# Two-layer decoder: windowed self-attention, cross-attention with feed-forward, final cross-attention

A Trainium2 kernel in raw Bass, and a series of changes to it. Each change is traced through the code, then its result is given.

The kernel runs 24 units, three stages of eight batches: windowed self-attention, cross-attention with a feed-forward part, and a last cross-attention with RMS normalisation. Each entry of `STEPS` mixes work of neighbouring units, and strings such as `SECOND_STEP` give the order of items that the engines follow. The tensor engine fills a two-entry PSUM ring emptied by the scalar engine and a three-entry ring emptied by the vector engine, counted by `act_filled`/`act_emptied` and `dve_filled`/`dve_emptied`. Gpsimd splits queries, keys and maxima into bf16 parts and does the normalisations, while sync moves inputs, parts and outputs. Engines run freely, and the explicit semaphore waits alone order them.

## The inputs

The reference program's inputs, by name, type and shape:

~~~text
x: float32 [8, 256, 128]
ctx_1024: float32 [8, 512, 128]
mask_BxS2_bf1: bool [8, 512]
L0_xattn_swq: float32 [128, 128]
L0_xattn_sbq: float32 [128]
L0_xattn_swk: float32 [128, 128]
L0_xattn_sbk: float32 [128]
L0_xattn_swv: float32 [128, 128]
L0_xattn_sbv: float32 [128]
L0_xattn_swo: float32 [128, 128]
L0_xattn_sbo: float32 [128]
L0_xattn_cwq: float32 [128, 128]
L0_xattn_cbq: float32 [128]
L0_xattn_cwk: float32 [128, 128]
L0_xattn_cbk: float32 [128]
L0_xattn_cwv: float32 [128, 128]
L0_xattn_cbv: float32 [128]
L0_xattn_cwo: float32 [128, 128]
L0_xattn_cbo: float32 [128]
L0_xattn_w1: float32 [128, 512]
L0_xattn_b1: float32 [512]
L0_xattn_w2: float32 [512, 128]
L0_xattn_b2: float32 [128]
L0_xattn_g1: float32 [128]
L0_xattn_be1: float32 [128]
L0_xattn_g2: float32 [128]
L0_xattn_be2: float32 [128]
L0_xattn_g3: float32 [128]
L0_xattn_be3: float32 [128]
L1_xattn_Wq: float32 [128, 128]
L1_xattn_Wk: float32 [128, 128]
L1_xattn_Wv: float32 [128, 128]
L1_xattn_Wo: float32 [128, 128]
L1_xattn_g_q: float32 [128]
L1_xattn_g_c: float32 [128]
L1_xattn_g_out: float32 [128]
~~~

## The kernel

This version passes the check below. Parts that the changes do not touch are left out, as marked.

~~~python
from contextlib import ExitStack
import numpy as np
import concourse.bass as bass
from concourse import mybir
ALU = mybir.AluOpType
ACT = mybir.ActivationFunctionType
AX = mybir.AxisListType
F32 = mybir.dt.float32
BF16 = mybir.dt.bfloat16
U8 = mybir.dt.uint8
U32 = mybir.dt.uint32
B, LQ, LK, D, H, FF, WIN = 8, 256, 512, 128, 16, 512, 64
DH = D // H
P = 128
QT = LQ // P
CT_N = LK // P
BLK = WIN
NBLK = LQ // BLK
PAD = BLK
SCALE = float(DH) ** -0.5
NEG = -1.0e30
CAP = 1.0e20
TINY = 1.0e-30
LN_EPS, RMS_EPS = 1e-5, 1e-6
QUADS = H // 4
PAIRS = (3, 2, 1)
NG = sum(PAIRS)
HALF = P // 2
LOCAL = H // 2
ROW_X = DH * NG
ROW_0 = ROW_X + 3
ROW_M = HALF - 3
STACKS = 3
KEYS = (LQ, LK, LK)
TILES = (QUADS, H, H)
MAXT = (QT * QUADS, QT * H, QT * H)
UNITS = 3 * B
class Unit:
    def __init__(self, index):
        self.index = index
        self.stage, self.batch = divmod(index, B)
        self.parity, self.stack = index % 2, index % STACKS
def unit(index):
    return Unit(index) if 0 <= index < UNITS else None
ACT_SMALL = ("XC", "Q", "K", "V", "A", "T", "H")
DVE_SMALL = ("B", "M0", "M1", "D", "O", "F")
FIRST_STEP = "XC Q K"
SECOND_STEP = "XC Q K X X V M0 X X B"
SELF = "S XC B3 S raw Q M1 K X D P0 X A S P1 X M0 O S X V P2"
LAST_SELF = ("X S XC X B3 X S raw Q X M1 D X P0 X K X S A X X P1 X S X M0 X O X X V X P2 X")
CROSS_FFN = ("X S XC X S B3 X S raw Q X S K M1 X H P0a X S D X P0b F X S X S A P1a X S sq0 O X S P1b X S V sq1 X S "
             "M0 P2a X S T sq2 X S P2b X S S P3a S")
CROSS = ("X S XC X S B3 X S raw Q X S K M1 X S P0a X S D X S P0b X S A P1a X S O X S P1b X S V sq0 X S M0 P2a "
         "X S sq1 X S P2b X S T sq2 X S P3a")
LAST_STEP = "B3 raw D A O"
ALL = (0, 1, 2, 3)
SQUARES_OF = {"sq0": (0, 1), "sq1": (2, 3), "sq2": (4, 5)}
class Step:
    def __init__(self, i):
        self.i = i
        self.main, self.nxt, self.n, self.ahead = unit(i), unit(i + 1), unit(i + 2), unit(i + 3)
        self.far = unit(i + 4)
        self.before, self.old = unit(i - 1), unit(i - 2)
        self.ffn, self.ffn_old = (u if u is not None and u.stage == 1 else None for u in (unit(i - 2), unit(i - 3)))
        self.items = [item for item in self.all_items() if item[1] is not None]
    def order(self):
        if self.i < 0:
            return FIRST_STEP if self.i == -2 else SECOND_STEP
        if self.main is None:
            return LAST_STEP
        if self.main.stage == 0:
            return SELF if self.nxt.stage == 0 else LAST_SELF
        return CROSS_FFN if self.ffn_old is not None else CROSS
# ... lines 74 to 106 left out
STEPS = [Step(i) for i in range(-2, UNITS + 1)]
# ... lines 108 to 121 left out
ACT_AT, DVE_AT = ring_places()
ACT_RING, DVE_RING = 2, 3
def values_before(u, quad=0, chunk=0):
    done = sum(4 if i < B else 8 for i in range(u.index))
    return done + (quad if u.stage == 0 else 2 * quad + chunk // 2)
def values_after(u):
    return values_before(u) + (4 if u.stage == 0 else 8)
STACK_LOADS = 16 * 4
def mask_loads(u):
    return 32 * ((u.index - u.stack) // STACKS - (2 * B + (u.stack - 2 * B) % STACKS - u.stack) // STACKS + 1)
def two_layer_kernel(nc, a, out):
    with ExitStack() as ctx:
        def sb(name, shape, dt=F32):
            return ctx.enter_context(nc.sbuf_tensor(name, shape, dt))
        def sem(name):
            return ctx.enter_context(nc.semaphore(name))
        aps = ctx.enter_context(nc.psum_tensor("aps", [P, ACT_RING, 1024], F32))
        dps = ctx.enter_context(nc.psum_tensor("dps", [P, DVE_RING, 512], F32))
        pv = ctx.enter_context(nc.psum_tensor("pv", [P, 512], F32))
# ... lines 141 to 168 left out
            def __init__(self, name):
                self.y, self.z, self.zg = (sb(name + end, [P, QT, D]) for end in ("_y", "_z", "_zg"))
                self.bst, self.bag = sb(name + "_bst", [P, QT, 6]), sb(name + "_bag", [P, QT, 2])
                self.sq, self.ysum = sb(name + "_sq", [P, D]), sb(name + "_ysum", [P, QT])
                self.ms, self.rs = sb(name + "_ms", [P, QT]), sb(name + "_rs", [P, QT])
                self.summed, self.stats = sem(name + "_summed"), sem(name + "_stats")
                self.root, self.normed, self.scaled = sem(name + "_root"), sem(name + "_normed"), sem(name + "_scaled")
# ... lines 176 to 195 left out
        bet = [rows[:, 7 + i, :] for i in range(3)]
        kmu = sb("kmu", [B, LK], U8)
        kmask = sb("kmask", [B, LK], BF16)
        qd = nc.dram_tensor("q_parts", [P, NG, LQ], BF16).ap()
        kd = nc.dram_tensor("k_parts", [P, NG, LK], BF16).ap()
        kmd = nc.dram_tensor("key_mask_rows", [B, LK], BF16).ap()
        qd_rows = qd.rearrange("(h d) g q -> (d g) h q", d=DH)
        kd_rows = kd.rearrange("(h d) g q -> (d g) h q", d=DH)
        x_first, win_loaded, first_loaded = sem("x_first"), sem("win_loaded"), sem("first_loaded")
        masks_loaded, ffn_loaded = sem("masks_loaded"), sem("ffn_loaded")
        consts_loaded, x_loaded = sem("consts_loaded"), sem("x_loaded")
        stack_zeroed = [sem(f"stack_zeroed{i}") for i in range(STACKS)]
        stack_rows = [sem(f"stack_rows{i}") for i in range(STACKS)]
        mask_rows = [sem(f"mask_rows{i}") for i in range(STACKS)]
        zeros_loaded = [sem(f"zeros_loaded{i}") for i in range(STACKS)]
        mask_loaded, mask_made, mask_stored = sem("mask_loaded"), sem("mask_made"), sem("mask_stored")
        zero_set, pads_set, values_set, power_set = sem("zero_set"), sem("pads_set"), sem("values_set"), sem("power_set")
        split_set = sem("split_set")
        qk_weights, v_weights, bias_cols, bias_made = (sem("qk_weights"), sem("v_weights"), sem("bias_cols"),
                                                       sem("bias_made"))
# ... lines 216 to 218 left out
        dve_filled, dve_emptied = sem("dve_filled"), sem("dve_emptied")
        q_steps, k_steps = sem("q_steps"), sem("k_steps")
        q_stored, k_stored = sem("q_stored"), sem("k_stored")
        stacks_loaded = sem("stacks_loaded")
        m_steps = [sem("m_steps0"), sem("m_steps1")]
        mrows_loaded = [sem("mrows_loaded0"), sem("mrows_loaded1")]
        pv_done, raw_copied = sem("pv_done"), sem("raw_copied")
        den_steps = sem("den_steps")
        xb_ready, x_ready, x2_steps = sem("xb_ready"), sem("x_ready"), sem("x2_steps")
        out_stored = sem("out_stored")
        waits_passed = sem("waits_passed")
        SQUARES = QT + CT_N
        def alone(eng):
            eng.sem_inc(waits_passed, 1)
        def rows_in(g, first, last):
            return slice(HALF * g + first, HALF * g + last)
        def halves(t):
            return t.rearrange("p t (g l) -> p t g l", g=2)
        def by_halves(weights):
            return weights.rearrange("p (a b e) -> p b a e", b=2, e=2 * DH)
        def as_halves(weights):
            return weights.rearrange("p (b a e) -> p b a e", b=2, a=QUADS)
        def ctx_loads(u):
            return 16 * ((u.index - B) // 2 + 1)
        def in_cross(u):
            return u.index - B
        def in_last(u):
            return u.index - 2 * B
# ... lines 247 to 261 left out
        def copy_rows(eng, i):
            for g in range(2):
                eng.dma_start(kst[i][rows_in(g, ROW_X, HALF), :, :], kst[0][rows_in(g, ROW_X, HALF), :, :]
                              ).then_inc(stack_rows[i], 16)
                eng.dma_start(qst[i][rows_in(g, ROW_X, ROW_0), :, :], qst[0][rows_in(g, ROW_X, ROW_0), :, :]
                              ).then_inc(stack_rows[i], 16)
        block = ctx.enter_context(nc.Block())
        def const_loads():
            yield wo[:, :, :], a["w_out"]
            yield rows[:, :, :], a["vectors"].rearrange("(o v) d -> o v d", o=1).to_broadcast([P, 10, D])
            yield pick[:, :], a["c_pick"]
        FIRST = 16 * 3
        CONSTS = 16 * len(list(const_loads()))
        STACK_ROWS = (16 * 10, 16 * 4, 16 * 4)
        @block.sync
        def _(sp):
            sp.dma_start(xs[:, 0:2, :, :], a["x"][0:2].rearrange("b (t p) d -> p b t d", p=P)).then_inc(x_first, 16)
            sp.dma_start(ident[:, :], a["c_ident"]).then_inc(x_first, 16)
            sp.dma_start(win[:, :, :], a["w_in"]).then_inc(win_loaded, 16)
            for g in range(2):
                sp.dma_start(qk_cols[rows_in(g, 0, HALF), :],
                             a["columns"][:, 0:4].rearrange("(a b e) n -> a b e n", b=2, e=2 * DH)[:, g, :, :]
                             ).then_inc(first_loaded, 16)
            sp.dma_start(cols[:, :], a["columns"]).then_inc(first_loaded, 16)
            sp.wait_ge(stack_zeroed[0], 2)
            load_rows(sp)
            def load_context(u):
                if u.index >= B + 2:
                    if u.stage == 1 or u.index - 2 < 2 * B:
                        sp.wait_ge(act_filled, ACT_AT["XC", u.index - 2] + 1)
                    else:
                        sp.wait_ge(inputs_normed, in_last(u) - 1)
                sp.dma_start(cin[u.parity][:, :, :], a["ctx_1024"][u.batch].rearrange("(t p) d -> p t d", p=P)
                             ).then_inc(ctx_loaded[u.parity], 16)
            def store_q(n):
                if n.index > 0:
                    sp.wait_ge(stacks_loaded, STACK_LOADS * n.index)
                sp.wait_ge(q_steps, 3 * n.index + 3)
                at = 0
                for count in PAIRS:
                    sp.dma_start(qd[:, at:at + count, :], qs[:, 0:count, :]).then_inc(q_stored, 16)
                    at += count
# ... lines 304 to 323 left out
            def load_stacks(n):
                nk = KEYS[n.stage]
                col = PAD if n.stage == 0 else 0
                k, q = kst[n.stack], qst[n.stack]
                if n.index < STACKS:
                    sp.wait_ge(stack_rows[n.stack], STACK_ROWS[n.stack])
                sp.wait_ge(q_stored, 48 * n.index + 48)
                for g in range(2):
                    sp.dma_start(q[rows_in(g, 0, ROW_X), :, :], qd_rows[:, LOCAL * g:LOCAL * g + LOCAL, :]
                                 ).then_inc(stacks_loaded, 16)
                sp.wait_ge(k_stored, 48 * n.index + 48)
                for g in range(2):
                    sp.dma_start(k[rows_in(g, 0, ROW_X), :, col:col + nk],
                                 kd_rows[:, LOCAL * g:LOCAL * g + LOCAL, 0:nk]).then_inc(stacks_loaded, 16)
            def store_out(u):
                sp.wait_ge(attn_norm.scaled, u.index + 1)
                sp.dma_start(out[u.batch].rearrange("(t p) d -> p t d", p=P), attn_norm.zg[:, :, :]
                             ).then_inc(out_stored, 16)
            def load_maxima(u, half):
                mine = slice(LOCAL // 2 * half, LOCAL // 2 * half + LOCAL // 2)
                sp.wait_ge(dve_emptied, DVE_AT[f"M{half}", u.index] + 1)
                for g in range(2):
                    sp.dma_start(qst[u.stack][rows_in(g, ROW_M, HALF), mine, :], mT[half][12 * g:12 * g + 12, :]
                                 ).then_inc(mrows_loaded[half], 16)
            for s in STEPS:
                if s.i == -1:
                    for i in range(1, STACKS):
                        sp.wait_ge(stack_zeroed[i], 2)
                        copy_rows(sp, i)
                    sp.dma_start(xs[:, 2:B, :, :], a["x"][2:B].rearrange("b (t p) d -> p b t d", p=P)
                                 ).then_inc(x_loaded, 16)
                if s.i == 0:
                    sp.dma_start(w1[:, :], a["L0_xattn_w1"]).then_inc(ffn_loaded, 16)
                    sp.dma_start(w2[:, :, :], a["L0_xattn_w2"].rearrange("(f p) d -> p f d", p=P)
                                 ).then_inc(ffn_loaded, 16)
                    sp.dma_start(kmu[:, :], a["mask_BxS2_bf1"]).then_inc(mask_loaded, 16)
                if s.i == 2:
                    sp.wait_ge(mask_made, 1)
                    sp.dma_start(kmd, kmask[:, :]).then_inc(mask_stored, 16)
                if s.main is not None:
                    load_maxima(s.main, 1)
                if s.far is not None and s.far.stage > 0:
                    load_context(s.far)
                if s.n is not None:
# ... lines 368 to 372 left out
                early = s.i == -2 or s.i >= B
                if s.n is not None and early:
                    load_stacks(s.n)
                if s.nxt is not None:
                    load_maxima(s.nxt, 0)
                if s.n is not None and not early:
                    load_stacks(s.n)
                if s.old is not None and s.old.stage == 2:
                    store_out(s.old)
            store_out(unit(UNITS - 1))
            sp.wait_ge(out_stored, 16 * B)
        @block.tensor
        def _(pe):
            pe.wait_ge(x_first, 32)
            def act_entry(*key):
                at = ACT_AT[key]
                if at >= ACT_RING:
                    pe.wait_ge(act_emptied, at - ACT_RING + 1)
                return aps[:, at % ACT_RING, :]
            def dve_entry(*key):
                at = DVE_AT[key]
                if at >= DVE_RING:
                    pe.wait_ge(dve_emptied, at - DVE_RING + 1)
                return dps[:, at % DVE_RING, :]
            def one_hot(g):
                return identb[rows_in(g, 0, HALF), HALF * g:HALF * g + BLK]
# ... lines 399 to 427 left out
            def max_scores(u, n):
                if n == 0:
# ... lines 430 to 434 left out
                    if u.index == 0:
                        pe.wait_ge(masks_loaded, 32)
                    if u.stage == 1 and u.batch < STACKS:
                        pe.wait_ge(zeros_loaded[u.stack], 32)
# ... lines 439 to 484 left out
            def act_small(name, u):
# ... lines 486 to 488 left out
                if name == "XC":
# ... lines 490 to 495 left out
                        pe.wait_ge(x_loaded, 16)
                    for t in range(QT):
                        src = xn[:, t, :] if s == 2 else xs[:, u.batch, t, :]
                        mm = nc.tensor.transpose(dst[:, t * P:(t + 1) * P], src, ident[:, :])
                    if s > 0:
                        for t in range(CT_N):
                            src = cn[:, t, :] if s == 2 else cin[u.parity][:, t, :]
                            mm = nc.tensor.transpose(dst[:, LQ + t * P:LQ + (t + 1) * P], src, ident[:, :])
                elif name == "Q":
                    pe.wait_ge(act_emptied, ACT_AT["XC", u.index] + 1)
                    if u.batch == 0:
                        pe.wait_ge(qk_weights, 2 * s + 1)
                    mm = nc.tensor.matmul(dst[:, 0:LQ], w[f"q{s}"], x[:, PAD:], start=True, stop=True)
                elif name == "K":
                    pe.wait_ge(act_emptied, ACT_AT["XC", u.index] + 1)
                    if u.batch == 0:
                        pe.wait_ge(qk_weights, 2 * s + 2)
                    mm = nc.tensor.matmul(dst[:, 0:KEYS[s]], w[f"k{s}"], x[:, PAD:] if s == 0 else ct,
                                          start=True, stop=True)
                elif name == "V":
                    if u.index == 0:
                        pe.wait_ge(win_loaded, 16)
                        pe.wait_ge(pads_set, 2)
                    if u.batch == 0 and s == 2:
                        pe.wait_ge(v_weights, 1)
                    pe.wait_ge(act_emptied, ACT_AT["XC", u.index] + 1)
                    for c in range(4):
                        src = x[:, c * BLK:c * BLK + P] if s == 0 else ct[:, c * P:(c + 1) * P]
                        mm = nc.tensor.matmul(dst[:, c * P:(c + 1) * P], src, w[f"v{s}"], start=True, stop=True)
                elif name == "A":
                    pe.wait_ge(dve_emptied, DVE_AT["D", u.index] + 1)
                    for t in range(QT):
                        mm = nc.tensor.transpose(dst[:, t * P:(t + 1) * P], att[:, t, :], ident[:, :])
                elif name == "T":
                    pe.wait_ge(x2_steps, 2 * in_cross(u) + 1)
                    for t in range(QT):
                        mm = nc.tensor.transpose(dst[:, t * P:(t + 1) * P], x2[:, t, :], ident[:, :])
                elif name == "H":
                    pe.wait_ge(act_emptied, ACT_AT["T", u.index] + 1)
                    if u.batch == 0:
                        pe.wait_ge(ffn_loaded, 32)
                    for f in range(FF // P):
                        mm = nc.tensor.matmul(dst[:, f * LQ:(f + 1) * LQ], w1[:, f * P:(f + 1) * P], x2T[:, :],
                                              start=True, stop=True)
                mm.then_inc(act_filled, 1)
            def dve_small(name, u):
                dst = dve_entry(name, u.index)
                s = u.stage
                if name == "B":
                    pe.wait_ge(consts_loaded, CONSTS)
                    pe.wait_ge(bias_cols, 2)
                    for k in range(2):
                        mm = nc.tensor.matmul(dst[:, k * D:(k + 1) * D], bvb[:, k, :], wo[:, k, :],
                                              start=True, stop=True)
                elif name == "D":
                    pe.wait_ge(raw_copied, u.index + 1)
                    for t in range(QT):
                        for r in range(2):
                            at = (2 * t + r) * 72
# ... lines 555 to 586 left out
        @block.scalar
        def _(act):
            act.dma_start(identb[:, :], a["c_identb"]).then_inc(masks_loaded, 16)
            act.dma_start(band[:, :], a["c_mask_q"][:, 1, :]).then_inc(masks_loaded, 16)
            act.wait_ge(power_set, 1)
            nc.scalar.copy(spare[:, :], minushalf[:, :])
            for dst, src in const_loads():
                act.dma_start(dst, src).then_inc(consts_loaded, 16)
            def entry(*key):
                act.wait_ge(act_filled, ACT_AT[key] + 1)
                return aps[:, ACT_AT[key] % ACT_RING, :]
            def exponentials(u, t):
                src = entry("S", u.index, t)
                quad, part = (t, 0) if u.stage == 0 else (t // 4, t % 4)
                if part % 2 == 0 and u.index > 0:
                    old = unit(u.index - 1)
                    act.wait_ge(pv_done, values_before(old, quad, 0 if old.stage == 0 else 2 if u.stage == 0 else part) + 1)
                nc.scalar.activation(probs[:, quad, part * 1024:(part + 1) * 1024], src, ACT.Exp, scale=SCALE
                                     ).then_inc(act_emptied, 1)
            def take(name, u):
                s = u.stage
                src = entry(name, u.index)
                if name == "XC":
                    n = LQ if s == 0 else LQ + LK
                    nc.scalar.copy(xc[u.parity][:, PAD:PAD + n], src[:, 0:n]).then_inc(act_emptied, 1)
                elif name in ("Q", "K"):
                    n = LQ if name == "Q" else KEYS[s]
                    dst, parts, steps, stored = (qf, qs, q_steps, q_stored) if name == "Q" else (kf, ks, k_steps, k_stored)
                    if u.index == 0:
                        act.wait_ge(first_loaded, FIRST)
                    if u.index > 0:
                        act.wait_ge(steps, 3 * u.index)
                        act.wait_ge(stored, 48 * u.index)
                    for to in (dst[:, 0:n], parts[:, 0, 0:n]):
                        if s == 2:
                            ins = nc.scalar.copy(to, src[:, 0:n])
                        else:
                            col = 2 * s + (name == "K")
                            ins = nc.scalar.activation(to, src[:, 0:n], ACT.Identity, bias=qk_cols[:, col:col + 1])
                    ins.then_inc(act_emptied, 1)
                elif name == "V":
                    if u.index < 2:
                        act.wait_ge(values_set, 2)
                    else:
                        act.wait_ge(pv_done, values_after(unit(u.index - 2)))
                    for gg in range(2):
                        first = 4 * gg
                        ins = nc.scalar.copy(
                            vp[u.parity][:, :, :, :].rearrange("p c (r h) e -> p (c r) h e", r=2)
                            [:, :, first:first + 4, 16 * gg:16 * gg + DH],
                            src[:, 0:512].rearrange("p (c r h d) -> p (c r) h d", c=4, r=2, d=DH)
                            [:, :, first:first + 4, :])
                    ins.then_inc(act_emptied, 1)
                elif name == "A":
                    if u.index > 0:
                        act.wait_ge(dve_filled, DVE_AT["O", u.index - 1] + 1)
                    nc.scalar.copy(attT[:, :], src[:, 0:LQ]).then_inc(act_emptied, 1)
                elif name == "T":
                    nc.scalar.copy(x2T[:, :], src[:, 0:LQ]).then_inc(act_emptied, 1)
                elif name == "H":
                    if u.batch > 0:
                        act.wait_ge(dve_filled, DVE_AT["F", u.index - 1] + 1)
                    for f in range(FF // P):
                        ins = nc.scalar.activation(hT[:, f, :], src[:, f * LQ:(f + 1) * LQ], ACT.Gelu,
                                                   bias=cols[:, 6 + f:7 + f])
                    ins.then_inc(act_emptied, 1)
            def copy_raw(u):
                act.wait_ge(pv_done, values_after(u))
                if u.index > 0:
                    act.wait_ge(dve_filled, DVE_AT["D", u.index - 1] + 1)
                nc.scalar.copy(raw[:, :], pv[:, :]).then_inc(raw_copied, 1)
            def square_inputs(u, which):
                if which[0] == 0:
                    act.wait_ge(x_ready, u.index - B + 1)
                    act.wait_ge(ctx_loaded[u.parity], ctx_loads(u))
                    if u.batch > 0:
                        act.wait_ge(means_made, 2 * in_last(u))
                for k in which:
                    src = xs[:, u.batch, k, :] if k < QT else cin[u.parity][:, k - QT, :]
                    if in_last(u) * SQUARES + k > 0:
                        act.wait_ge(squares_summed, in_last(u) * SQUARES + k)
                    nc.scalar.activation(nsq[:, :], src, ACT.Square, accum_out=nsum[:, k:k + 1]
                                         ).then_inc(squares_summed, 1)
            for s in STEPS:
                for kind, u, what in s.items:
                    if kind == "scores":
                        exponentials(u, what)
                    elif kind == "act":
                        take(what, u)
                    elif kind == "raw":
                        copy_raw(u)
                    elif kind == "squares":
                        square_inputs(u, what)
        @block.vector
        def _(dve):
            nc.vector.memset(minushalf[:, :], -0.5).then_inc(power_set, 1)
            nc.vector.memset(zero[:, :], 0.0).then_inc(zero_set, 1)
            nc.vector.memset(kst[2][:, :, :].bitcast(U32), 0).then_inc(stack_zeroed[2], 1)
            nc.vector.memset(qst[2][:, :, :].bitcast(U32), 0).then_inc(stack_zeroed[2], 1)
            dve.wait_ge(win_loaded, 16)
            for s in range(3):
                if s == 2:
                    dve.wait_ge(first_loaded, FIRST)
                for i, n in enumerate("qk"):
                    dst, src = as_halves(w[n + str(s)]), by_halves(win[:, 3 * s + i, :])
                    if s == 2:
                        ins = nc.vector.tensor_scalar(dst, src, cols[:, 4 + i:5 + i], None, ALU.mult)
                    else:
                        ins = nc.vector.tensor_copy(dst, src)
                    ins.then_inc(qk_weights, 1)
            nc.vector.tensor_scalar(w["v2"], win[:, 8, :], cols[:, 5:6], None, ALU.mult).then_inc(v_weights, 1)
            for i in range(2):
                nc.vector.memset(xc[i][:, 0:PAD], 0.0).then_inc(pads_set, 1)
            dve.wait_ge(zero_set, 1)
            for s in range(2):
                nc.vector.tensor_scalar(bvb[:, s, :], zero[:, :], cols[:, 10 + s:11 + s], None, ALU.add
                                        ).then_inc(bias_cols, 1)
            for i in range(2):
                nc.vector.memset(vp[i][:, :, :, :], 0.0).then_inc(zero_set, 1)
            for i in range(2):
                dve.wait_ge(zero_set, 2 + i)
                for gg in range(2):
                    for r in range(2):
# ... lines 710 to 712 left out
            def make_key_mask():
                dve.wait_ge(mask_loaded, 16)
                nc.vector.tensor_scalar(kmask[:, :], kmu[:, :], -NEG, NEG, ALU.mult, ALU.add).then_inc(mask_made, 1)
            def entry(*key):
                dve.wait_ge(dve_filled, DVE_AT[key] + 1)
                return dps[:, DVE_AT[key] % DVE_RING, :]
            def maximum(u, n):
                src = entry("X", u.index, n)
                half = n // (MAXT[u.stage] // 2)
                if n % (MAXT[u.stage] // 2) == 0 and u.index > 0:
                    dve.wait_ge(m_steps[half], 5 * u.index)
                g, tile = n % 2, n // 2 % QT
                if u.stage == 0:
                    at = 8 * half + 4 * g
                    ins = nc.vector.tensor_reduce(negmax[:, tile, at:at + 4], src.rearrange("p (h k) -> p h k", h=4),
                                                  AX.X, ALU.max, negate=True)
                else:
                    at = 8 * half + 4 * g + n // 4 % 4
                    ins = nc.vector.tensor_reduce(negmax[:, tile, at:at + 1], src, AX.X, ALU.max, negate=True)
                ins.then_inc(dve_emptied, 1)
            def take(name, u):
                s = u.stage
                src = entry(name, u.index)
                if name == "B":
                    dve.wait_ge(consts_loaded, CONSTS)
                    nc.vector.tensor_tensor(bo2[0][:, :], src[:, 0:D], bob[0], ALU.add).then_inc(bias_made, 1)
                    nc.vector.tensor_tensor(bo2[1][:, :], src[:, D:2 * D], bob[1], ALU.add).then_inc(dve_emptied, 1)
                elif name == "D":
                    both = src[:, 0:4 * 72].rearrange("p (g c) -> p g c", g=4)
                    nc.vector.tensor_scalar(den[:, :, :], both[:, :, 64:72], TINY, None, ALU.max).then_inc(den_steps, 1)
                    dve.wait_ge(den_steps, 2 * u.index + 1)
                    nc.vector.reciprocal(rden[:, :, :], den[:, :, :]).then_inc(den_steps, 1)
                    dve.wait_ge(den_steps, 2 * u.index + 2)
                    if u.index > 0:
                        dve.wait_ge(act_filled, ACT_AT["A", u.index - 1] + 1)
                    nc.vector.tensor_tensor(
                        att[:, :, :].rearrange("p t (r h d) -> p (t r) h d", r=2, d=DH),
                        both[:, :, 0:64].rearrange("p g (h d) -> p g h d", d=DH),
                        rden[:, :, :].rearrange("p g (h o) -> p g h o", o=1).to_broadcast([P, 4, 8, DH]),
                        ALU.mult).then_inc(dve_emptied, 1)
                elif name in ("M0", "M1"):
                    half = int(name[1])
                    if u.index > 0:
                        dve.wait_ge(mrows_loaded[half], 32 * u.index)
                    nc.vector.tensor_copy(mT[half][:, :], src.bitcast(BF16)[0:3 * H // 2, 0:LQ]).then_inc(dve_emptied, 1)
                elif name in ("O", "F"):
                    chain, other = (attn_norm, xb) if name == "O" else (ffn_norm, x2b[u.parity])
                    count = u.index if name == "O" else in_cross(u)
                    if name == "O":
                        dve.wait_ge(xb_ready, u.index + 1)
                    else:
                        dve.wait_ge(x2_steps, 2 * in_cross(u) + 2)
                    if count > 0:
                        dve.wait_ge(chain.scaled, count)
                        alone(dve)
                    nc.vector.tensor_tensor(chain.y[:, :, :].rearrange("p t d -> p (t d)"), src[:, 0:QT * D],
                                            other[:, :, :].rearrange("p t d -> p (t d)"), ALU.add
                                            ).then_inc(dve_emptied, 1)
                    dve.wait_ge(dve_emptied, DVE_AT[name, u.index] + 1)
                    for t in range(QT):
                        if s == 2:
                            nc.vector.tensor_tensor_reduce(chain.sq[:, :], chain.y[:, t, :], chain.y[:, t, :], 1.0, 0.0,
                                                           ALU.mult, ALU.add, chain.ysum[:, t:t + 1]
                                                           ).then_inc(chain.stats, 1)
                            if t < QT - 1:
                                dve.wait_ge(chain.stats, QT * count + t + 1)
                        else:
                            nc.vector.bn_stats(chain.bst[:, t, :], chain.y[:, t, :]).then_inc(chain.summed, 1)
                    if s < 2:
                        for t in range(QT):
                            dve.wait_ge(chain.summed, QT * count + t + 1)
                            alone(dve)
                            nc.vector.bn_aggr(chain.bag[:, t, :], chain.bst[:, t, :]).then_inc(chain.stats, 1)
            for s in STEPS:
                if s.i == 1:
                    make_key_mask()
                for kind, u, what in s.items:
                    if kind == "maxima":
# ... lines 791 to 795 left out
        def _(pool):
            for i in range(2):
                nc.gpsimd.memset(kst[i][:, :, :].bitcast(U32), 0).then_inc(stack_zeroed[i], 1)
                nc.gpsimd.memset(qst[i][:, :, :].bitcast(U32), 0).then_inc(stack_zeroed[i], 1)
            for i in range(2):
                nc.gpsimd.memset(msplit[i][:, :, :], 0.0).then_inc(split_set, 1)
            pool.wait_ge(split_set, 2)
            pool.wait_ge(power_set, 1)
            def rows_of(t):
                return t.rearrange("p (o d) -> p o d", o=1).to_broadcast([P, QT, D])
            def split_maxima(u, half):
# ... lines 807 to 814 left out
                part = [parts[:, :, :, i, :] for i in range(3)]
                nc.gpsimd.tensor_scalar(cap, src, CAP, None, ALU.min).then_inc(steps, 1)
                nc.gpsimd.tensor_scalar(part[0], src, CAP, None, ALU.min).then_inc(steps, 1)
                pool.wait_ge(steps, 5 * u.index + 2)
                nc.gpsimd.tensor_tensor(rest, cap, part[0], ALU.subtract).then_inc(steps, 1)
                nc.gpsimd.tensor_tensor(part[1], cap, part[0], ALU.subtract).then_inc(steps, 1)
                pool.wait_ge(steps, 5 * u.index + 4)
                nc.gpsimd.tensor_tensor(part[2], rest, part[1], ALU.subtract).then_inc(steps, 1)
            def norm_inputs(u):
                pool.wait_ge(squares_summed, SQUARES * (in_last(u) + 1))
                alone(pool)
                nc.gpsimd.tensor_scalar(nms[:, :], nsum[:, :], 1.0 / D, RMS_EPS, ALU.mult, ALU.add
                                        ).then_inc(means_made, 1)
                pool.wait_ge(means_made, 2 * in_last(u) + 1)
                nc.gpsimd.tensor_tensor(nrs[:, :], nms[:, :], minushalf[:, 0:SQUARES], ALU.pow
                                        ).then_inc(means_made, 1)
                pool.wait_ge(means_made, 2 * in_last(u) + 2)
                pool.wait_ge(act_filled, ACT_AT["XC", u.index - 1] + 1)
                alone(pool)
                r = nrs[:, :].rearrange("p (t o) -> p t o", o=1).to_broadcast([P, SQUARES, D])
                nc.gpsimd.tensor_tensor(xn[:, :, :], xs[:, u.batch, :, :], r[:, 0:QT, :], ALU.mult)
                nc.gpsimd.tensor_tensor(cn[:, :, :], cin[u.parity][:, :, :], r[:, QT:, :], ALU.mult
                                        ).then_inc(inputs_normed, 1)
            def split(u, src, rest, parts, n, name, steps):
                pool.wait_ge(act_emptied, ACT_AT[name, u.index] + 1)
                nc.gpsimd.tensor_tensor(rest[:, 0:n], src[:, 0:n], parts[:, 0, 0:n], ALU.subtract).then_inc(steps, 1)
                nc.gpsimd.tensor_tensor(parts[:, 1, 0:n], src[:, 0:n], parts[:, 0, 0:n], ALU.subtract
                                        ).then_inc(steps, 1)
# ... lines 843 to 861 left out
            def root(chain, u, count):
                pool.wait_ge(chain.stats, QT * count + QT)
                alone(pool)
                if u.stage == 2:
                    nc.gpsimd.tensor_scalar(chain.ms[:, :], chain.ysum[:, :], 1.0 / D, RMS_EPS, ALU.mult, ALU.add
                                            ).then_inc(chain.root, 1)
                else:
                    src = chain.bag[:, :, 1:2].rearrange("p t o -> p (t o)")
                    nc.gpsimd.tensor_scalar(chain.ms[:, :], src, LN_EPS, None, ALU.add).then_inc(chain.root, 1)
                pool.wait_ge(chain.root, 2 * count + 1)
                nc.gpsimd.tensor_tensor(chain.rs[:, :], chain.ms[:, :], minushalf[:, 0:QT], ALU.pow
                                        ).then_inc(chain.root, 1)
                pool.wait_ge(chain.root, 2 * count + 2)
            def layer_norm(chain, u, count, g, dst, ready):
                root(chain, u, count)
                for t in range(QT):
                    nc.gpsimd.tensor_scalar(chain.z[:, t, :], chain.y[:, t, :], chain.bag[:, t, 0:1],
                                            chain.rs[:, t:t + 1], ALU.subtract, ALU.mult).then_inc(chain.normed, 1)
                pool.wait_ge(chain.normed, QT * count + QT)
                nc.gpsimd.tensor_tensor(chain.zg[:, :, :], chain.z[:, :, :], rows_of(gam[g]), ALU.mult
                                        ).then_inc(chain.scaled, 1)
                pool.wait_ge(chain.scaled, count + 1)
                nc.gpsimd.tensor_tensor(dst[:, :, :], chain.zg[:, :, :], rows_of(bet[g]), ALU.add
                                        ).then_inc(ready, 1)
            def finish_attention(u):
                chain = attn_norm
                if u.stage == 2:
                    if u.batch > 0:
                        pool.wait_ge(out_stored, 16 * u.batch)
                    root(chain, u, u.index)
                    for t in range(QT):
                        nc.gpsimd.tensor_scalar(chain.z[:, t, :], chain.y[:, t, :], chain.rs[:, t:t + 1], None,
                                                ALU.mult).then_inc(chain.normed, 1)
                    pool.wait_ge(chain.normed, QT * u.index + QT)
                    nc.gpsimd.tensor_tensor(chain.zg[:, :, :], chain.z[:, :, :], rows_of(gam[3]), ALU.mult
                                            ).then_inc(chain.scaled, 1)
                elif u.stage == 0:
                    layer_norm(chain, u, u.index, 0, xs[:, u.batch, :, :], x_ready)
                else:
                    if u.batch > 0:
                        pool.wait_ge(act_filled, ACT_AT["T", u.index - 1] + 1)
                    if u.batch > 1:
                        pool.wait_ge(dve_emptied, DVE_AT["F", u.index - 2] + 1)
                    layer_norm(chain, u, u.index, 1, x2, x2_steps)
                    pool.wait_ge(x2_steps, 2 * in_cross(u) + 1)
                    nc.gpsimd.tensor_tensor(x2b[u.parity][:, :, :], x2[:, :, :], rows_of(b2b), ALU.add).then_inc(x2_steps, 1)
            for s in STEPS:
                if s.main is not None:
# ... lines 910 to 917 left out
                    finish_attention(s.old)
                if s.nxt is not None:
                    split_maxima(s.nxt, 0)
                if s.old is not None and late:
                    finish_attention(s.old)
                if s.ahead is not None and s.ahead.stage == 2:
                    norm_inputs(s.ahead)
                if s.ffn_old is not None:
                    layer_norm(ffn_norm, s.ffn_old, in_cross(s.ffn_old), 2, xs[:, s.ffn_old.batch, :, :], x_ready)
            finish_attention(unit(UNITS - 1))
def shape_constants():
    bf = np.dtype("bfloat16")
    c = {}
    c["c_ident"] = np.eye(P, dtype=np.float32)
    c["c_identb"] = np.eye(P, dtype=np.float32).astype(bf)
    j = np.arange(2 * BLK)[:, None]
    i = np.arange(BLK)[None, :]
    band = (j <= i + BLK) & (j > i)
    first = band & (j >= BLK)
    c["c_mask_t"] = np.where(np.concatenate([first] + [band] * (NBLK - 1), 1), 0.0, NEG).astype(bf)
    c["c_mask_q"] = np.where(np.stack([np.concatenate([first.T, band.T]), np.concatenate([band.T, band.T])], 1),
                             0.0, NEG).astype(bf)
    pick = np.zeros((P, 72), np.float32)
    for gg in range(2):
        for j4 in range(4):
            for d in range(DH):
                pick[32 * j4 + 16 * gg + d, DH * (4 * gg + j4) + d] = 1.0
            pick[32 * j4 + 16 * gg + DH, 64 + 4 * gg + j4] = 1.0
    c["c_pick"] = pick
    slope = 2.0 ** (-8.0 * np.arange(1, H + 1) / H)
    place = np.arange(PAD + LQ) - (PAD + LQ) // 2
    rest = (slope[:, None] * place[None, :] / SCALE)
    parts = []
    for _ in range(3):
        parts.append(rest.astype(bf))
        rest = rest - parts[-1].astype(np.float64)
    c["c_slopes"] = np.stack(parts)
    c["c_ones"] = np.ones((3, H, LK), bf)
    c["c_zeros"] = np.zeros((3, H // 2, LK), bf)
    return c
def kernel(**inputs):
# ... lines 959 to 963 left out
    def take(*names):
        return [np.asarray(given.pop(n)) for n in names]
# ... lines 966 to 977 left out
    for name, value in given.items():
        value = np.ascontiguousarray(value)
        arrays[f"in_{name}_dram"] = value
        args[name] = nc.dram_tensor(f"in_{name}_dram", value.shape, _mybir.dt.from_np(value.dtype),
                                    kind="ExternalInput").ap()
    out = nc.dram_tensor("out_0_dram", (B, LQ, D), F32, kind="ExternalOutput").ap()
# ... lines 984 to 987 left out
~~~

## The check

Each version is built for the chip and then run in the instruction-level simulator with its race detector on. The run must end, and the outputs must be finite and agree with the reference within bounds. A version can fail by a data race (a PSUM bank conflict among them), a semaphore race, a deadlock, NaN or inf, wrong values, a read of memory that it has not written, or a refusal by the build. The simulator fills memory that was never written with NaN and refuses most reads of bytes that still belong to an earlier tile.

## Change 1, to the kernel above

~~~diff
--- before.py
+++ after.py
@@ -202,7 +202,7 @@
         qd_rows = qd.rearrange("(h d) g q -> (d g) h q", d=DH)
         kd_rows = kd.rearrange("(h d) g q -> (d g) h q", d=DH)
         x_first, win_loaded, first_loaded = sem("x_first"), sem("win_loaded"), sem("first_loaded")
-        masks_loaded, ffn_loaded = sem("masks_loaded"), sem("ffn_loaded")
+        masks_loaded = sem("masks_loaded")
         consts_loaded, x_loaded = sem("consts_loaded"), sem("x_loaded")
         stack_zeroed = [sem(f"stack_zeroed{i}") for i in range(STACKS)]
         stack_rows = [sem(f"stack_rows{i}") for i in range(STACKS)]
@@ -271,7 +271,8 @@
             yield rows[:, :, :], a["vectors"].rearrange("(o v) d -> o v d", o=1).to_broadcast([P, 10, D])
             yield pick[:, :], a["c_pick"]
         FIRST = 16 * 3
-        CONSTS = 16 * len(list(const_loads()))
+        EARLY = 16 * len(list(const_loads()))
+        CONSTS = EARLY + 32
         STACK_ROWS = (16 * 10, 16 * 4, 16 * 4)
         @block.sync
         def _(sp):
@@ -353,9 +354,9 @@
                     sp.dma_start(xs[:, 2:B, :, :], a["x"][2:B].rearrange("b (t p) d -> p b t d", p=P)
                                  ).then_inc(x_loaded, 16)
                 if s.i == 0:
-                    sp.dma_start(w1[:, :], a["L0_xattn_w1"]).then_inc(ffn_loaded, 16)
+                    sp.dma_start(w1[:, :], a["L0_xattn_w1"]).then_inc(consts_loaded, 16)
                     sp.dma_start(w2[:, :, :], a["L0_xattn_w2"].rearrange("(f p) d -> p f d", p=P)
-                                 ).then_inc(ffn_loaded, 16)
+                                 ).then_inc(consts_loaded, 16)
                     sp.dma_start(kmu[:, :], a["mask_BxS2_bf1"]).then_inc(mask_loaded, 16)
                 if s.i == 2:
                     sp.wait_ge(mask_made, 1)
@@ -533,7 +534,7 @@
                 elif name == "H":
                     pe.wait_ge(act_emptied, ACT_AT["T", u.index] + 1)
                     if u.batch == 0:
-                        pe.wait_ge(ffn_loaded, 32)
+                        pe.wait_ge(consts_loaded, CONSTS)
                     for f in range(FF // P):
                         mm = nc.tensor.matmul(dst[:, f * LQ:(f + 1) * LQ], w1[:, f * P:(f + 1) * P], x2T[:, :],
                                               start=True, stop=True)
@@ -734,7 +735,7 @@
                 s = u.stage
                 src = entry(name, u.index)
                 if name == "B":
-                    dve.wait_ge(consts_loaded, CONSTS)
+                    dve.wait_ge(consts_loaded, EARLY)
                     nc.vector.tensor_tensor(bo2[0][:, :], src[:, 0:D], bob[0], ALU.add).then_inc(bias_made, 1)
                     nc.vector.tensor_tensor(bo2[1][:, :], src[:, D:2 * D], bob[1], ALU.add).then_inc(dve_emptied, 1)
                 elif name == "D":
~~~

The w1 and w2 loads now add to `consts_loaded` instead of `ffn_loaded`, `CONSTS` grows by 32, and the vector engine's `B` waits for the new `EARLY`. Two things are to be checked: whether sync reaches the `w1` and `w2` loads without needing anything that follows the tensor engine's `CONSTS` wait in `B`, and whether `rows` has landed when the vector engine's `B` reads `bob`.

`SECOND_STEP = "XC Q K X X V M0 X X B"` is the order at step -1, and sync issues both loads under `if s.i == 0:`. In step -1 sync waits for the `stack_zeroed` memsets, in `store_q` for `stacks_loaded` at 64, which its own loads for unit 0 raise, and for `q_steps` at 6, in `store_k` for `k_steps` at 6, in `load_maxima` for `dve_emptied` up to `M0` of unit 0, and in `load_stacks` for `stack_rows`, which its own copies raise, and for 96 counts each of `q_stored` and `k_stored` for unit 1. The `Q`, `K` and `M0` behind those counts stand in front of `B`. Sync therefore reaches `w1` and `w2` while the tensor engine is held in `B`, and no circle closes.

Five loads add 16 each: `wo`, `rows` and `pick` make `EARLY` = 48, and `w1` and `w2` bring `CONSTS` to 80. At 80 no load is outstanding, which covers the wait in `H` too.

On the vector engine `src = entry(name, u.index)` first waits for `dve_filled`, which belongs to the matmuls that the tensor engine issues after seeing 80. The wait for 48 that follows finds all five loads complete, so `rows` has landed when `bob[0]` is read.

Verdict: it passes the check.

Result: the version passed the check.

## Change 2, to the kernel above

~~~diff
--- before.py
+++ after.py
@@ -225,7 +225,8 @@
         pv_done, raw_copied = sem("pv_done"), sem("raw_copied")
         den_steps = sem("den_steps")
         xb_ready, x_ready, x2_steps = sem("xb_ready"), sem("x_ready"), sem("x2_steps")
-        out_stored = sem("out_stored")
+        out_stored, last_stored = sem("out_stored"), sem("last_stored")
+        last_root, last_powered, last_scaled = sem("last_root"), sem("last_powered"), sem("last_scaled")
         waits_passed = sem("waits_passed")
         SQUARES = QT + CT_N
         def alone(eng):
@@ -379,8 +380,11 @@
                     load_stacks(s.n)
                 if s.old is not None and s.old.stage == 2:
                     store_out(s.old)
-            store_out(unit(UNITS - 1))
+            sp.wait_ge(last_scaled, 1)
+            sp.dma_start(out[B - 1].rearrange("(t p) d -> p t d", p=P)[:, 0, :], attn_norm.zg[:, 0, :]
+                         ).then_inc(out_stored, 16)
             sp.wait_ge(out_stored, 16 * B)
+            sp.wait_ge(last_stored, 16)
         @block.tensor
         def _(pe):
             pe.wait_ge(x_first, 32)
@@ -677,6 +681,9 @@
                         copy_raw(u)
                     elif kind == "squares":
                         square_inputs(u, what)
+            act.wait_ge(last_scaled, QT)
+            act.dma_start(out[B - 1].rearrange("(t p) d -> p t d", p=P)[:, 1, :], attn_norm.zg[:, 1, :]
+                          ).then_inc(last_stored, 16)
         @block.vector
         def _(dve):
             nc.vector.memset(minushalf[:, :], -0.5).then_inc(power_set, 1)
@@ -730,6 +737,17 @@
                     at = 8 * half + 4 * g + n // 4 % 4
                     ins = nc.vector.tensor_reduce(negmax[:, tile, at:at + 1], src, AX.X, ALU.max, negate=True)
                 ins.then_inc(dve_emptied, 1)
+            def normalise_last(u):
+                chain = attn_norm
+                dve.wait_ge(chain.stats, QT * u.index + QT)
+                nc.vector.tensor_scalar(chain.ms[:, :], chain.ysum[:, :], 1.0 / D, RMS_EPS, ALU.mult, ALU.add
+                                        ).then_inc(last_root, 1)
+                dve.wait_ge(last_powered, 1)
+                dve.wait_ge(out_stored, 16 * u.batch)
+                alone(dve)
+                for t in range(QT):
+                    nc.vector.scalar_tensor_tensor(chain.zg[:, t, :], chain.y[:, t, :], chain.rs[:, t:t + 1], gam[3],
+                                                   ALU.mult, ALU.mult).then_inc(last_scaled, 1)
             def take(name, u):
                 s = u.stage
                 src = entry(name, u.index)
@@ -778,6 +796,8 @@
                                 dve.wait_ge(chain.stats, QT * count + t + 1)
                         else:
                             nc.vector.bn_stats(chain.bst[:, t, :], chain.y[:, t, :]).then_inc(chain.summed, 1)
+                    if u.index == UNITS - 1:
+                        normalise_last(u)
                     if s < 2:
                         for t in range(QT):
                             dve.wait_ge(chain.summed, QT * count + t + 1)
@@ -924,7 +944,9 @@
                     norm_inputs(s.ahead)
                 if s.ffn_old is not None:
                     layer_norm(ffn_norm, s.ffn_old, in_cross(s.ffn_old), 2, xs[:, s.ffn_old.batch, :, :], x_ready)
-            finish_attention(unit(UNITS - 1))
+            pool.wait_ge(last_root, 1)
+            nc.gpsimd.tensor_tensor(attn_norm.rs[:, :], attn_norm.ms[:, :], minushalf[:, 0:QT], ALU.pow
+                                    ).then_inc(last_powered, 1)
 def shape_constants():
     bf = np.dtype("bfloat16")
     c = {}
~~~

The last unit's normalisation moves to the vector engine, with the power left on gpsimd, and its output is stored in two halves from two queues. Two things are to be checked: whether the previous unit's store has finished reading `attn_norm.zg` before `normalise_last` overwrites it, and whether `last_root` and `last_powered` order every access to `attn_norm.ms` and `attn_norm.rs` across the two engines.

The last unit has index 23 and batch 7, so `dve.wait_ge(out_stored, 16 * u.batch)` asks for 112. `STEPS` ends at step 24, where `s.old` is unit 22; the loop's `store_out` calls cover units 16 to 22, seven stores of 16. The eighth increment of `out_stored` comes from sync's half store behind `sp.wait_ge(last_scaled, 1)`, which `normalise_last` raises after its own wait. At 112 all seven stores have finished reading `attn_norm.zg`.

Before writing `chain.y`, `take` waits for `chain.scaled` at 23. Gpsimd raises that count after unit 22's `root` has used `ms` and `rs`, so the vector engine may overwrite `ms`. `chain.stats` at 2 * 23 + 2 = 48 covers both columns of `ysum`.

The write of `ms` raises `last_root` to 1; gpsimd waits for it, reads `ms`, writes `rs` and raises `last_powered` to 1, for which the vector engine waits before reading `rs`. Both crossings are ordered. `last_scaled` at 1 and 2 then releases the two half stores, and sync waits for 128 and 16.

Verdict: it passes the check.

Result: the version passed the check.

## Change 3, to the kernel above

~~~diff
--- before.py
+++ after.py
@@ -514,9 +514,7 @@
                                           start=True, stop=True)
                 elif name == "V":
                     if u.index == 0:
-                        pe.wait_ge(win_loaded, 16)
                         pe.wait_ge(pads_set, 2)
-                    if u.batch == 0 and s == 2:
                         pe.wait_ge(v_weights, 1)
                     pe.wait_ge(act_emptied, ACT_AT["XC", u.index] + 1)
                     for c in range(4):
~~~

The tensor engine's `V` drops its `win_loaded` wait, and its `v_weights` wait moves from the third stage's first unit to unit 0. Two things are to be checked: whether `v_weights` at 1 implies that the `win` load has landed before `V` reads the first stages' weights, and whether the vector engine reaches that increment without needing anything behind unit 0's `V`.

The increment of `v_weights` hangs on the `tensor_scalar` that writes `w["v2"]` from `win[:, 8, :]`. In the vector engine's stream this instruction stands behind `dve.wait_ge(win_loaded, 16)`. One load adds to `win_loaded`, and 16 is its full count, so the whole of `win` is in SBUF before that instruction starts. A tensor engine that has seen `v_weights` at 1 is therefore ordered after the `win` load through the vector engine. The wait sits at unit 0's `V`, and later `V` items, including those of the third stage from unit 16 that read `w["v2"]`, follow it in the tensor engine's stream.

Ahead of that increment the vector engine has four memsets, the six `qk_weights` writes and two waits, `win_loaded` at 16 and `first_loaded` at `FIRST` = 48. Sync issues all four loads concerned before its first wait, `sp.wait_ge(stack_zeroed[0], 2)`. The two `pads_set` memsets come after and add no wait. Nothing on this path passes through the tensor engine, so unit 0's `V` is released.

Verdict: it passes the check.

Result: the version passed the check.
